# A change to a kernel

A Trainium2 kernel in raw Bass. Each change is traced through the code before it is run; then its result is given, and at the end why.

## The inputs

From the reference program:

~~~python
kernel_name = 'mk_gnn_preln_d2_gnn_r8_5d20ee'
~~~

The reference program's inputs, by name, type and shape:

~~~text
x: float32 [6250, 48]
src: int32 [200000]
dst: int32 [200000]
edge_attr_40: float32 [200000, 40]
edge_weight: float32 [200000]
node_type_119: int32 [6250]
node_vec: float32 [6250]
L0_gnn_Wq: float32 [4, 48, 48]
L0_gnn_gq: float32 [4, 48]
L0_gnn_bq: float32 [4, 48]
L0_gnn_Wk: float32 [4, 48, 48]
L0_gnn_gk: float32 [4, 48]
L0_gnn_bk: float32 [4, 48]
L0_gnn_Wm: float32 [4, 48, 48]
L0_gnn_Wu: float32 [4, 96, 48]
L0_gnn_go: float32 [4, 48]
L0_gnn_bo: float32 [4, 48]
L0_gnn_F1W: float32 [40, 48]
L0_gnn_F1b: float32 [48]
L0_gnn_F2W: float32 [48, 48]
L0_gnn_F2b: float32 [48]
L0_gnn_gn: float32 [48]
L0_gnn_bn: float32 [48]
L0_gnn_emb: float32 [119, 32]
L0_gnn_adapt: float32 [32, 32]
~~~

## The kernel

This version passes the check below. Parts that the changes do not touch are left out, as marked.

~~~python
from contextlib import ExitStack
import concourse.bass as bass
from concourse import mybir
F32, BF16, FP8, I32 = mybir.dt.float32, mybir.dt.bfloat16, mybir.dt.float8e4, mybir.dt.int32
ALU, ACT, AX = mybir.AluOpType, mybir.ActivationFunctionType, mybir.AxisListType
ds = bass.ds
N, E, H, RBF, L, G, NELEM = 6250, 200000, 48, 40, 4, 32, 119
CUT, KSTEP, ALPHA = 6.0, 5, 0.8
P = 128
NB = -(-N // P)
TAIL = N - (NB - 1) * P
NPAD = NB * P
# ... lines 13 to 18 left out
CELLS = NB * NB
GRID = CELLS * P
NOV = E // P
NX = NOV + CELLS
SPARE, ZERO = NX, NX + 1
XW = 49
F_SRC, F_DST, F_W, F_BS, F_BD, RW = XW, XW + 1, XW + 2, XW + 3, XW + 4, XW + 5
GC = 7
NG = NB // GC
# ... lines 28 to 32 left out
BIG = 1e30
HALF_PI = 1.5707963267948966
ENGINES = ("sync", "tensor", "vector", "scalar", "gpsimd")
def build(nc, x, src, dst, edge_attr_40, edge_weight, node_type_119, node_vec, Wq, gq, bq, Wk, gk, bk, Wm, Wu, go,
          bo, F1W, F1b, F2W, F2b, gn, bn, emb, adapt, out):
    REC = nc.dram_tensor("edge_records", (GRID + (NX + 2) * P, RW), F32)
# ... lines 39 to 49 stand in the diff
            return ctx.enter_context(nc.semaphore(name))
        order, turn, absorb = sem("order"), sem("turn"), sem("absorb")
        s_load, s_edges, s_pe, s_dve, s_rank, s_idx = (sem(n) for n in
            ("prep_load", "edge_loads", "prep_pe", "prep_dve", "rank_done", "slots_done"))
        s_asm = sem("records_assembled")
        s_scat = [sem(f"records_scattered_{k}") for k in range(10)]
# ... lines 56 to 61 stand in the diff
        gathered = Rows("cells_gathered", NG, "tensor")
        slotted = Rows("slots_filled", 3, "tensor")
        max_gathered = Rows("maxima_gathered", 1, "tensor")
        summed = Rows("cells_summed", NG, "tensor")
        dve_link = Rows("dve_link", NG, "vector")
        multiplied = Rows("scores_multiplied", NG, "vector")
# ... lines 68 to 113 left out
        adj_taken = Rows("gate_adjacency_taken", NG, "scalar")
# ... lines 115 to 123 left out
        hots_stored = [Rows(f"gate_hots_stored_{g}", 32, "sync") for g in range(NG)]
# ... lines 125 to 134 left out
        def sb(stack, name, shape, dt=F32):
            return stack.enter_context(nc.sbuf_tensor(name, shape, dt))
        X = sb(ctx, "X", [P, NB, H])
        HN = sb(ctx, "HN", [P, NB, H])
# ... lines 139 to 148 left out
        ident = sb(ctx, "ident", [P, P])
# ... lines 150 to 163 left out
        n_extra = sb(ctx, "n_extra", [1, 1], I32)
        n_all = sb(ctx, "n_all", [1, 1], I32)
# ... lines 166 to 170 left out
        def bank(b, n=1):
            return psum[:, b * 512:(b + n) * 512]
        with scope() as st:
            src_i, dst_i = sb(st, "src_i", [EP, ET], I32), sb(st, "dst_i", [EP, ET], I32)
            tmp_i = sb(st, "tmp_i", [EP, ET], I32)
# ... lines 176 to 181 left out
            cell_i = sb(st, "cell_i", [NB, 2, NB], I32)
# ... lines 183 to 193 left out
            slot_i = sb(st, "slot_i", [EP, 4, NS], I32)
# ... lines 195 to 197 left out
        with scope() as st:
            z_row = sb(st, "z_row", [NELEM, NPAD], I32)
# ... lines 200 to 203 left out
        with scope() as st:
# ... lines 205 to 207 left out
                HT = sb(s2, "HT", [H, NPAD])
# ... lines 209 to 211 left out
                ze_tab = sb(s2, "ze_tab", [P, NB, 2 * G])
            with scope() as s2:
                rec = sb(s2, "rec", [P, GC, RW])
                td_row = sb(s2, "td_row", [P, 3, DW], BF16)
                ts_row = sb(s2, "ts_row", [P, 3, KW], BF16)
# ... lines 217 to 223 stand in the diff
                gate = sb(s2, "gate", [P, GC, H])
                cw = sb(s2, "cw", [P, 3, GC])
                val = sb(s2, "val", [P, GC, KW])
                xk = sb(s2, "xk", [P, GC, KW])
                runmax = sb(s2, "runmax", [P, P])
# ... lines 229 to 231 left out
                ES = sb(s2, "ES", [P, 2, 1])
                V1 = sb(s2, "V1", [P, 1, KW])
                pick = sb(s2, "pick", [1, 4], I32)
                copied = sb(s2, "copied", [P, RW])
            with scope() as s2:
# ... lines 237 to 243 stand in the diff
                src_g = sb(s2, "src_g", [P, GC, G])
                pairs = sb(s2, "pairs", [P, GC, G])
                pair_sum = sb(s2, "pair_sum", [P, GC])
                gates = sb(s2, "gates", [P, 2, GC, H])
                angle = sb(s2, "angle", [P, NB])
# ... lines 249 to 254 left out
                same = sb(s2, "same", [P, 2, GC, P], FP8)
# ... lines 256 to 258 left out
            with scope() as s2:
                hs_t = sb(s2, "hs_t", [P, 2, NG, GC, P], FP8)
                hd_t = sb(s2, "hd_t", [P, 2, NG, GC, P], FP8)
                hs = sb(s2, "hs", [P, 2, NG, GC, P], FP8)
# ... lines 263 to 275 left out
            with scope() as s2:
                bad = sb(s2, "bad", [NB, 4, NB])
                bad_i = sb(s2, "bad_i", [NB, 3, NB], I32)
                hi_hot = sb(s2, "hi_hot", [NB, NB, P], BF16)
                lo_hot = sb(s2, "lo_hot", [NB, NB, 32], BF16)
                lo_ids = sb(s2, "lo_ids", [NB, NB, 2, 32], BF16)
                list_f = sb(s2, "list_f", [P, 4, 32])
# ... lines 283 to 296 stand in the diff
            count = [0]
            def serial(steps, wait_last=False):
                for who, fn, inc in steps:
                    if who == name:
                        e.wait_ge(order, count[0])
                        fn(e).then_inc(order, inc)
                    count[0] += inc
            def barrier():
                for who in ENGINES:
                    if who == name:
                        e.wait_ge(order, count[0])
                        e.drain().then_inc(order, 1)
                    count[0] += 1
                e.wait_ge(order, count[0])
# ... lines 311 to 329 left out
            def in_turn(steps):
                off = 0
                for who, fn, inc in steps:
                    if who == name:
                        e.wait_ge(turn, e.snap(turns, min_val=1, max_val=1 << 29) + off)
                        e.sem_inc(absorb, 1)
                        fn(e).then_inc(turn, inc)
                    off += inc
                e.reg_add(turns, turns, off)
# ... lines 339 to 341 left out
            def sy(fn): return ("sync", fn, 16)
            def po(fn): return ("gpsimd", fn, 1)
            def v(fn): return ("vector", fn, 1)
            def a(fn): return ("scalar", fn, 1)
            def t(fn): return ("tensor", fn, 1)
            def many(fns):
                def run(e):
                    for f in fns:
                        last = f(e)
                    return last
                return run
            def bc(ap, shape):
                return ap.broadcast_to(shape)
            def load_all():
                flat = lambda w: w.rearrange("l h -> (l h)").partition_broadcast(P)
                vec = lambda w: w.partition_broadcast(P)
                col = lambda w: w.rearrange("(h o) -> h o", o=1)
                x_main = x[0:(NB - 1) * P, :].rearrange("(b p) h -> p b h", p=P)
                steps = [
                    v(lambda e: e.memset(X[:, :, :], 0.0)),
# ... lines 362 to 401 left out
            def count_cells():
# ... lines 403 to 427 left out
                if name == "vector":
                    e.tensor_scalar(iota_f[:, :], iota_f[:, :], 1.0, None, ALU.subtract).then_inc(s_hdve, 1)
                    e.wait_ge(s_hdve, 1)
                    for g in range(groups):
# ... lines 432 to 435 left out
                        e.tensor_tensor(one_bd[:, g % 2], iota49(HG), bd_f[:, c0:c0 + HG].unsqueeze(2).broadcast_to([EP, HG, NB]), ALU.is_equal).then_inc(s_hdve, 1)
# ... lines 437 to 473 left out
            def extra_count(held, most):
                e.wait_ge(order, count[0])
                e.sem_inc(absorb, 1)
                return e.value_load(held[0:1, 0:1], min_val=0, max_val=most)
            def fill_extra():
                barrier()
# ... lines 480 to 484 left out
                barrier()
            def place_edges():
# ... lines 487 to 578 left out
                barrier()
                serial([v(lambda e: e.tensor_scalar(iota_f[:, :], iota_f[:, :], 1.0, None, ALU.add))])
            def wide(ap, w=H):
                return ap.unsqueeze(2).broadcast_to([P, NB, w])
# ... lines 583 to 601 left out
            def split(parts, of, rest):
                return [
                    a(lambda e: e.copy(parts[0], of)),
                    v(lambda e: e.tensor_tensor(rest, of, parts[0], ALU.subtract)),
                    a(lambda e: e.copy(parts[1], rest)),
                    v(lambda e: e.tensor_tensor(parts[2], rest, parts[1], ALU.subtract)),
                ]
# ... lines 609 to 618 left out
            def per_block(to, width, products):
                fit = 512 // width
                steps = []
                for b0 in range(0, NB, 8 * fit):
                    n = min(8 * fit, NB - b0)
                    spot = lambda k: bank(k // fit)[:, (k % fit) * width:(k % fit + 1) * width]
# ... lines 625 to 687 left out
            def layer_update(l):
# ... lines 689 to 702 left out
                steps += [
# ... lines 704 to 707 left out
                    v(lambda e: e.tensor_tensor(W1[:, :, 0:H], W2[:, :, 0:H], HN[:, :, :], ALU.add)),
                    *normalise(HN[:, :, :], W1[:, :, 0:H], W2[:, :, 0:H], LP[:, 4, l, :], LP[:, 5, l, :]),
                ]
                serial(steps)
            def bd_of(bd, k, n=1):
                return slice(bd + k, bd + k + n) if isinstance(bd, int) else ds(bd, n)
            def build_one_hots(n, ohg):
                spots = bank(0, 2)
                where = lambda f: rec[:, 0:n, f:f + 1].broadcast_to([P, n, P])
                iotas = iota_f[:, :].unsqueeze(1).broadcast_to([P, n, P])
                flip = lambda of: t(many([lambda e, c=c: e.matmul(spots[:, c * P:(c + 1) * P], of[:, c, :], ident8[:, :], start=True, stop=True) for c in range(n)]))
                take = lambda k: a(lambda e: e.activation(ohg[:, k, 0:n, :], spots[:, 0:n * P].rearrange("p (c e) -> p c e", c=n), ACT.Copy, saturate=False))
                return [
                    v(lambda e: e.tensor_tensor(ohg[:, 2, 0:n, :], iotas, where(F_SRC), ALU.is_equal, saturate=False)),
                    v(lambda e: e.tensor_tensor(oh_d[:, 0:n, :], iotas, where(F_DST), ALU.is_equal, saturate=False)),
                    flip(ohg[:, 2, :, :]), take(0), flip(oh_d[:, :, :]), take(1),
                ]
            def gather(n, spot, hot, rows, width):
                return t(many([lambda e, c=c, k=k: e.matmul(spot(c), hot[:, c, :], rows(c, k)[:, 0:width], start=k == 0, stop=k == 2)
                               for c in range(n) for k in range(3)]))
            def stage_src(bs, w=KW):
                return v(lambda e: e.tensor_copy(ts_row[:, :, 0:w], TS[:, :, ds(bs, 1), 0:w].rearrange("p k o w -> p k (o w)")))
            def stage_dst(bd, w=DW):
                return v(lambda e: e.tensor_copy(td_row[:, :, 0:w], TD[:, :, ds(bd, 1), 0:w].rearrange("p k o w -> p k (o w)")))
            def dst_rows(bd):
                return (lambda c, k: TD[:, k, bd + c, :]) if isinstance(bd, int) else (lambda c, k: td_row[:, k, :])
            src_rows = lambda c, k: ts_row[:, k, :]
            def scatter(n, hots, vals, spot):
                return t(many([lambda e, c=c: e.matmul(spot, hots[:, c, :], vals[:, c, :], start=c == 0, stop=c == n - 1) for c in range(n)]))
# ... lines 737 to 740 left out
            def gate_values(n, ohg, bs, bd):
                both = range(0, n * P, 512)
                return [
                    t(many([lambda e, c=c: e.transpose(bank(0, 2)[0:RBF, c * P:(c + 1) * P], rec[:, c, 0:RBF], ident[:, :]) for c in range(n)])),
                    v(lambda e: e.tensor_copy(attrT[:, 0:n * P], bank(0, 2)[0:RBF, 0:n * P])),
                    t(many([lambda e, k=k: e.matmul(bank(0, 2)[0:H, k:min(k + 512, n * P)], F1[0:RBF, 0:H], attrT[:, k:min(k + 512, n * P)], start=True, stop=True)
                            for k in both])),
                    a(lambda e: e.activation(act1[:, 0:n * P], bank(0, 2)[0:H, 0:n * P], ACT.Silu, bias=F1B[:, 0:1])),
                    t(many([f for c in range(n) for f in (
                        lambda e, c=c: e.matmul(bank(5)[:, c * H:(c + 1) * H], act1[:, c * P:(c + 1) * P], F2[0:H, :], start=True, stop=False),
                        lambda e, c=c: e.matmul(bank(5)[:, c * H:(c + 1) * H], ones_row[:, :], F2B[:, :], start=False, stop=True))])),
                    gather(n, lambda c: d_spot(c)[:, 0:GW], ohg[:, 1], dst_rows(bd), GW),
                    gather(n, lambda c: q_spot(c)[:, 0:G], ohg[:, 0], src_rows, G),
                    a(lambda e: e.copy(src_e[:, 0:n, :], q_all(n, G))),
                    v(lambda e: e.tensor_tensor(src_e[:, 0:n, :], src_e[:, 0:n, :], d_all(n)[:, :, KW:GW], ALU.mult)),
                    v(lambda e: e.tensor_reduce(cw[:, 2, 0:n], src_e[:, 0:n, :], AX.X, ALU.add)),
                    v(lambda e: e.tensor_tensor(gate[:, 0:n, :], bank(5)[:, 0:n * H].rearrange("p (c h) -> p c h", h=H),
                                                cw[:, 2, 0:n].unsqueeze(2).broadcast_to([P, n, H]), ALU.add)),
# ... lines 759 to 764 left out
                    v(lambda e: e.tensor_tensor(val[:, 0:n, 0:H], gate[:, 0:n, :], cw[:, 0, 0:n].unsqueeze(2).broadcast_to([P, n, H]), ALU.mult)),
                    v(lambda e: e.tensor_copy(val[:, 0:n, H:KW], d_all(n)[:, :, H:KW])),
                    a(lambda e: e.copy(os32[:, 0:n, :], ohg[:, 2, 0:n, :])),
                    scatter(n, os32, val, bank(6)[:, 0:KW]),
                    v(lambda e: e.tensor_tensor(ACC[:, ds(bs, 1), :], ACC[:, ds(bs, 1), :], bank(6)[:, 0:KW].unsqueeze(1), ALU.add)),
                ]
            def degrees(n, bd):
                return [
# ... lines 773 to 786 stand in the diff
            def plain_chunk(j):
                in_turn([sy(lambda e: e.dma_start(rec[:, 0, :], rec_extra[ds(j, 1), :, :].rearrange("o p w -> (o p) w")))])
                in_turn_end()
            def listed_chunk(j):
                one = lambda k, most: e.value_load(pick[0:1, k:k + 1], min_val=0, max_val=most)
                in_turn([sy(lambda e: e.dma_start(pick[:, :], LIST[ds(j, 1), :]))])
                in_turn_end()
                b, c, to, of = one(0, NB - 1), one(1, NB - 1), one(2, SPARE), one(3, ZERO)
                in_turn([
                    sy(lambda e: e.dma_start(copied[:, :], rec_cells[ds(b, 1), :, ds(c, 1), :].rearrange("o p q w -> (o p q) w"))),
                    sy(lambda e: e.dma_start(rec_extra[ds(to, 1), :, :].rearrange("o p w -> (o p) w"), copied[:, :])),
                    sy(lambda e: e.dma_start(rec[:, 0, :], rec_extra[ds(of, 1), :, :].rearrange("o p w -> (o p) w"))),
                ])
                in_turn_end()
            def extra_chunks(body, held, most, take=plain_chunk):
                barrier()
                n = extra_count(held, most)
                with e.If(n > 0):
                    with e.Fori(0, n) as j:
                        take(j)
                        bs = e.value_load(rec[0:1, 0, F_BS:F_BS + 1].bitcast(I32), min_val=0, max_val=NB - 1)
                        bd = e.value_load(rec[0:1, 0, F_BD:F_BD + 1].bitcast(I32), min_val=0, max_val=NB - 1)
                        in_turn([(who, lambda e: e.drain(), 1) for who in ENGINES])
                        in_turn(body(bs, bd))
                    in_turn_end()
                barrier()
            def gate_row(b, p, now=True, then=True):
                sl = lambda r: slice(r, r + 1) if isinstance(r, int) else ds(r, 1)
# ... lines 815 to 817 left out
                cols = lambda k: slice(of(k) * GC, (of(k) + 1) * GC)
                wide_a, wide_b, wide_c = bank(0, 2), bank(2, 2), bank(4, 2)
# ... lines 820 to 831 left out
                def stages(plan):
                    for g in range(NG):
                        for lag, fn in plan:
                            if now if g - lag >= 0 else then:
                                fn(g - lag)
                if name == "sync":
                    if now:
                        of_row(recs_loaded, 16, back=1)
                        of_row(hidden, NG, back=2)
                        e.dma_start(recs_g[:, p, :, :].rearrange("p c w -> p (c w)"),
                                    rec_rows[sl(b), :, :].rearrange("o p w -> (o p) w")).then_inc(recs_loaded.sem, 16)
                    if then:
                        for g in range(NG):
                            of_row(dst_taken, g + 1, back=1)
# ... lines 846 to 853 stand in the diff
                if name == "tensor":
                    def flip_attr(k):
                        until_row(recs_loaded, k, 16)
                        until(activated, k - 1)
                        for c in range(GC):
                            last = e.transpose(wide_a[0:RBF, c * P:(c + 1) * P], recs_g[:, par(k), of(k) * GC + c, 0:RBF], ident[:, :])
                        last.then_inc(attr_flipped.sem, 1)
                    def flip_src(k):
                        until(hot_src, k)
                        until(same_taken, k - 1)
                        for c in range(GC):
                            last = e.matmul(wide_b[:, c * P:(c + 1) * P], hots[:, of(k), 2, c, :], ident8[:, :], start=True, stop=True)
# ... lines 866 to 877 left out
                    def make_adj(k):
                        until(src_taken, k)
                        for c in range(GC):
                            last = e.matmul(wide_b[:, c * P:(c + 1) * P], hots[:, of(k), 2, c, :], hots_dst[:, of(k), c, :], start=True, stop=True)
                        last.then_inc(adj_made.sem, 1)
                    def make_same(k):
                        until(adj_taken, k)
                        for c in range(GC):
                            last = e.matmul(wide_b[:, c * P:(c + 1) * P], hots[:, of(k), 0, c, :], hots[:, of(k), 0, c, :], start=True, stop=True)
# ... lines 887 to 902 left out
                    def look_up(k):
                        until_row(table_staged, k)
                        if now or k + 1 < 0:
# ... lines 906 to 923 left out
                if name == "vector":
# ... lines 925 to 927 left out
                    def make_hot(k):
# ... lines 929 to 931 left out
                        e.tensor_tensor(hots[:, of(k), 2, :, :], iota_f[:, :].unsqueeze(1).broadcast_to([P, GC, P]),
                                        recs_g[:, par(k), cols(k), F_SRC:F_SRC + 1].broadcast_to([P, GC, P]), ALU.is_equal, saturate=False).then_inc(hot_src.sem, 1)
                        e.tensor_tensor(hots_dst[:, of(k), :, :], iota_f[:, :].unsqueeze(1).broadcast_to([P, GC, P]),
                                        recs_g[:, par(k), cols(k), F_DST:F_DST + 1].broadcast_to([P, GC, P]), ALU.is_equal, saturate=False).then_inc(hot_dst.sem, 1)
# ... lines 936 to 950 left out
                    def make_values(k):
# ... lines 952 to 954 left out
                        e.tensor_reduce(pair_sum[:, :], pairs[:, :, :], AX.X, ALU.add).then_inc(pair_added.sem, 1)
# ... lines 956 to 958 left out
                        e.tensor_tensor(gates[:, 0, :, :], mlp, pair_sum[:, :].unsqueeze(2).broadcast_to([P, GC, H]), ALU.add).then_inc(mlp_taken.sem, 1)
# ... lines 960 to 964 left out
                        e.tensor_tensor(vals_g[:, of(k), :, 0:H], gates[:, 1, :, :], cutoff[:, par(k), cols(k)].unsqueeze(2).broadcast_to([P, GC, H]), ALU.mult).then_inc(valued.sem, 1)
                    def take_same(k):
                        until(same_made, k)
                        until(ranked, k - 2)
                        e.tensor_tensor(same[:, buf(k), :, :], wide_b[:, 0:GC * P].rearrange("p (c e) -> p c e", c=GC),
                                        before_e[:, :].unsqueeze(1).broadcast_to([P, GC, P]), ALU.mult, saturate=False).then_inc(same_taken.sem, 1)
                    def take_ranks(k):
                        if of(k) == NG - 1:
# ... lines 973 to 976 left out
                            slot = iota_f[:, 0:KS].unsqueeze(1).broadcast_to([P, NB, KS])
                            e.tensor_tensor(slots_g[:, 0], slot, counted[:, 0:NB].unsqueeze(2).broadcast_to([P, NB, KS]), ALU.is_equal)
                            e.tensor_scalar(crowded[:, sl(b - 1), :], counted[:, NB:2 * NB].unsqueeze(1), float(KS + 1), None, ALU.is_gt)
                            e.tensor_tensor(slots_g[:, 1], slot, counted[:, NB:2 * NB].unsqueeze(2).broadcast_to([P, NB, KS]), ALU.is_ge).then_inc(slots_made.sem, 1)
                    def add_row(k):
                        if of(k) == NG - 1:
                            until(scattered, k)
                            e.tensor_reduce(sum_g[:, :], total.rearrange("p (k w) -> p w k", k=3), AX.X, ALU.add).then_inc(row_added.sem, 1)
                            of_row(row_added, 1, back=1)
                            e.tensor_tensor(ACC[:, sl(b - 1), :], ACC[:, sl(b - 1), :], sum_g[:, :].unsqueeze(1), ALU.add)
                    stages([(0, angles), (2, take_same), (1, take_attr), (4, take_ranks), (3, make_values), (0, make_hot), (5, add_row), (1, cut)])
                if name == "scalar":
# ... lines 989 to 992 left out
                    def take_hot(j, flipped, taken, at):
                        def take(k):
                            until(flipped, k)
                            of_row(hots_stored[of(k)], 32, back=1 - k // NG)
                            e.activation(hots[:, of(k), j, :, :], at[:, 0:GC * P].rearrange("p (c e) -> p c e", c=GC), ACT.Copy, saturate=False).then_inc(taken.sem, 1)
# ... lines 998 to 1000 left out
                        until(looked_up, k - 2)
                        e.activation(act_t[0:H, buf(k), :], wide_a[0:H, 0:GC * P], ACT.Silu, bias=F1B[:, 0:1]).then_inc(activated.sem, 1)
                    def copy_src(k):
                        until(looked_up, k)
                        until(pair_made, k - 1)
# ... lines 1006 to 1012 stand in the diff
                        e.copy(vals3_g[:, of(k), :, 0, :], vals_g[:, of(k), :, :]).then_inc(first_part.sem, 1)
                    def second(k):
                        until(first_rest, k)
                        e.copy(vals3_g[:, of(k), :, 1, :], vals_g[:, of(k), :, :]).then_inc(second_part.sem, 1)
                    stages([(3, copy_src), (1, take_hot(0, src_flipped, src_taken, wide_b)), (1, activate), (3, first),
                            (1, take_hot(1, dst_flipped, dst_taken, wide_c)), (3, second), (1, take_adj), (0, wave_of)])
                if name == "gpsimd":
                    def stage_table(k):
                        if of(k) == 0:
                            of_row(looked_up, NG, back=2)
                            e.tensor_copy(table_g[:, p, :, :], TS[:, :, sl(b), 0:G].rearrange("p k o w -> p k (o w)")).then_inc(table_staged.sem, 1)
                    def rest(k):
                        until(first_part, k)
                        e.tensor_tensor(vals_g[:, of(k), :, :], vals_g[:, of(k), :, :], vals3_g[:, of(k), :, 0, :], ALU.subtract).then_inc(first_rest.sem, 1)
                    def third(k):
                        until(second_part, k)
                        e.tensor_tensor(vals3_g[:, of(k), :, 2, :], vals_g[:, of(k), :, :], vals3_g[:, of(k), :, 1, :], ALU.subtract).then_inc(third_part.sem, 1)
                    stages([(0, stage_table), (3, rest), (3, third)])
                if now:
                    e.reg_add(row, row, 1)
            def gate_pass():
                serial([v(lambda e: e.memset(act_t[:, :, :], 1.0)), v(lambda e: e.memset(attr_t[:, :, :], 1.0)),
                        v(lambda e: e.tensor_scalar(before_e[:, :], iota_f[:, :], 1.0, part_f[:, 0:1], ALU.subtract, ALU.is_gt))])
                barrier()
                gate_row(0, 0, then=False)
# ... lines 1038 to 1040 left out
                gate_row(NB, 1, now=False)
                if name == "sync":
                    for g in range(NG):
                        of_row(hots_stored[g], 32, back=1)
# ... lines 1045 to 1047 left out
                extra_chunks(lambda bs, bd: [stage_src(bs, G), stage_dst(bd, GW), *build_one_hots(1, oh[:, 0]), *degrees(1, bd), *gate_values(1, oh[:, 0], bs, bd)],
                             n_all, NX, listed_chunk)
            def list_extra():
                barrier()
                is_bad, before, spot, spare = (bad[:, k] for k in range(4))
                spot_i, hi_i, lo_i = (bad_i[:, k] for k in range(3))
                place, early, to, of = (list_f[:, k] for k in range(4))
                at = lambda ap, n: ap.unsqueeze(2).broadcast_to([NB, NB, n])
                count_to = lambda n: iota_f[0:NB, 0:n].unsqueeze(1).broadcast_to([NB, NB, n])
                serial([
                    t(many([lambda e, b=b: e.matmul(bank(0)[0:NB, b:b + 1], crowded[:, b, :], ones16[:, :], start=True, stop=True) for b in range(NB)])),
                    v(lambda e: e.tensor_scalar(is_bad, bank(0)[0:NB, 0:NB], 0.5, None, ALU.is_gt)),
                    v(lambda e: e.tensor_tensor_scan(before, is_bad, is_bad, 0.0, ALU.add, ALU.bypass)),
                    v(lambda e: e.tensor_scalar(spare, iota_f[0:NB, 0:NB], 1.0, part_f[0:NB, 0:1], ALU.subtract, ALU.is_gt)),
                    t(lambda e: e.matmul(bank(1)[0:NB, 0:1], spare, before[:, NB - 1:NB], start=True, stop=True)),
                    t(lambda e: e.matmul(bank(2)[0:1, 0:1], ones_f[0:NB, 0:1], before[:, NB - 1:NB], start=True, stop=True)),
                    v(lambda e: e.tensor_scalar(n_all[0:1, 0:1], bank(2)[0:1, 0:1], extra_f[0:1, 0:1], None, ALU.add)),
                    v(lambda e: e.tensor_scalar(spot, before, bank(1)[0:NB, 0:1], extra_f[0:NB, 0:1], ALU.add, ALU.add)),
                    v(lambda e: e.tensor_tensor(spot, spot, is_bad, ALU.mult)),
                    v(lambda e: e.tensor_scalar(spot_i, spot, 1.0, None, ALU.subtract)),
# ... lines 1068 to 1071 left out
                    v(lambda e: e.tensor_scalar(spare, iota_f[0:NB, 0:NB], 1.0, None, ALU.subtract)),
                    v(lambda e: e.tensor_tensor(hi_hot[:, :, :], count_to(P), at(is_bad, P), ALU.is_equal)),
                    v(lambda e: e.tensor_tensor(lo_hot[:, :, :], count_to(32), at(before, 32), ALU.is_equal)),
                    v(lambda e: e.tensor_tensor(lo_ids[:, :, 0, :], lo_hot[:, :, :], at(spare, 32), ALU.mult)),
                    v(lambda e: e.tensor_scalar(lo_ids[:, :, 1, :], lo_hot[:, :, :], part_f[0:NB, 0:1], None, ALU.mult)),
                    t(many([lambda e, b=b: e.matmul(bank(3)[:, 0:64], hi_hot[:, b, :], lo_ids[:, b, :, :].rearrange("p k i -> p (k i)"),
# ... lines 1078 to 1138 left out
            def attention_row(b, p, rows=range(4), ahead=True):
                sl = lambda r: slice(r, r + 1) if isinstance(r, int) else ds(r, 1)
# ... lines 1141 to 1273 left out
                if name == "vector":
# ... lines 1275 to 1285 left out
                    def score_cells(g):
                        if 0 in rows:
                            e.wait_ge(multiplied.sem, nth(multiplied, g + 1))
                            e.tensor_reduce(score[:, p, cols(g), 0], xks[:, 1], AX.X, ALU.add).then_inc(scored.sem, 1)
                    def cut_scores(h, back=0):
# ... lines 1291 to 1296 left out
                        e.tensor_tensor(score[:, w, part, 1], score[:, w, part, 0], score_high[:, w, part, 0], ALU.subtract).then_inc(score_rest.sem, 1)
                        e.wait_ge(score_rest.sem, nth(score_rest, h + 1, back))
                        e.sem_inc(absorb, 1)
                        e.tensor_tensor(score[:, w, part, 2], score[:, w, part, 1], score_high[:, w, part, 1], ALU.subtract).then_inc(sliced.sem, 1)
                    def add_slots(i, back):
                        if back in rows:
# ... lines 1303 to 1305 left out
                            e.tensor_reduce(slot_sum[:, 3 * GC * KS * i:3 * GC * KS * i + n], bank(6)[:, 0:3 * n].rearrange("p (s j) -> p s j", j=3),
                                            AX.X, ALU.add).then_inc(slots_added.sem, 1)
                    def take_max(back):
                        if back in rows:
                            e.wait_ge(slots_added.sem, nth(slots_added, 3, back))
                            e.sem_inc(absorb, 1)
                            e.tensor_reduce(top[:, 3:4], slot_sum[:, :], AX.X, ALU.max).then_inc(topped.sem, 1)
                            e.wait_ge(topped.sem, nth(topped, 1, back))
                            e.sem_inc(absorb, 1)
                            e.tensor_tensor(top[:, 0:1], top[:, 3:4], SMAX[:, sl(b - back)], ALU.max).then_inc(topped.sem, 1)
                    def fold_max(back):
                        if back in rows:
                            e.wait_ge(max_gathered.sem, nth(max_gathered, 1, back))
                            e.sem_inc(absorb, 1)
                            e.tensor_reduce(edge_top[:, 0, :], bank(6)[:, 0:3 * NB].rearrange("p (c k) -> p c k", k=3), AX.X, ALU.add).then_inc(folded.sem, 1)
                    def add_row(back):
                        if back in rows:
# ... lines 1323 to 1326 left out
                            e.tensor_reduce(row_sum[:, :], bank(7)[:, 0:3 * KW].rearrange("p (k w) -> p w k", k=3), AX.X, ALU.add).then_inc(added.sem, 1)
# ... lines 1328 to 1354 left out
                if name == "scalar":
                    def carry(g):
                        if 0 in rows:
# ... lines 1358 to 1361 left out
                            e.copy(carry_h[:, p, cols(g), 0:H], Dall(g)[:, :, KW:DW]).then_inc(carried.sem, 1)
# ... lines 1363 to 1394 left out
                if name == "gpsimd":
                    def stage_next():
                        if ahead:
                            e.wait_ge(gathered.sem, nth(gathered, NG, 1))
                            e.sem_inc(absorb, 1)
                            e.tensor_copy(ts2[:, q, :, :], TS[:, :, sl(b + 1), :].rearrange("p k o w -> p k (o w)")).then_inc(staged.sem, 1)
                    def place(i, back=0):
# ... lines 1402 to 1411 left out
                        e.tensor_tensor(placed_s[:, trio(i), :, :], slots[:, w, 0, trio(i), :].unsqueeze(3).broadcast_to([P, n, KS, 3]),
                                        score_high[:, w, trio(i), :].unsqueeze(2).broadcast_to([P, n, KS, 3]), ALU.mult).then_inc(placed.sem, 1)
                    def less(g, back):
                        if back in rows:
                            e.wait_ge(scaled.sem, nth(scaled, g + 1, back))
                            e.sem_inc(absorb, 1)
                            e.tensor_tensor(vals[:, cols(g), 1, :], vals[:, cols(g), 0, :], val_high[:, cols(g), 0, :], ALU.subtract).then_inc(less_high.sem, 1)
                    def finish(g, back):
                        if back in rows:
                            e.wait_ge(less_high.sem, nth(less_high, g + 1, back))
                            e.sem_inc(absorb, 1)
                            e.tensor_tensor(vals[:, cols(g), 2, :], vals[:, cols(g), 1, :], val_high[:, cols(g), 1, :], ALU.subtract).then_inc(weighted.sem, 1)
                    def part_top(back):
# ... lines 1425 to 1428 left out
                        e.tensor_tensor(top[:, 1:2], top[:, 0:1], top_high[:, 0:1], ALU.subtract).then_inc(parted.sem, 1)
# ... lines 1430 to 1432 left out
                        e.tensor_tensor(top[:, 2:3], top[:, 1:2], top_high[:, 1:2], ALU.subtract).then_inc(parted.sem, 1)
                    def bound(back):
# ... lines 1435 to 1438 left out
                        e.tensor_tensor(edge_top[:, 1, :], score[:, par(back), :, 0], edge_top[:, 0, :], ALU.subtract).then_inc(bounded.sem, 1)
# ... lines 1440 to 1444 left out
                    def keep_row(back):
                        if back in rows:
                            e.wait_ge(added.sem, nth(added, 1, back))
                            e.sem_inc(absorb, 1)
                            e.tensor_tensor(ACC[:, sl(b - back), :], ACC[:, sl(b - back), :], row_sum[:, :].unsqueeze(1), ALU.add).then_inc(row_kept.sem, 1)
# ... lines 1450 to 1473 left out
            def at_row(r):
                return slice(r, r + 1) if isinstance(r, int) else ds(r, 1)
# ... lines 1476 to 1481 left out
            def load_hots(r, to, part, done, groups=range(NG)):
                g0, g1 = groups[0], groups[-1] + 1
                e.dma_start(to[:, g0:g1].rearrange("p g c e -> p g (c e)").bitcast(F32),
                            OHD[at_row(r), g0:g1, :, part * GC * P // 4:(part + 1) * GC * P // 4].rearrange("o g p w -> p (o g) w")).then_inc(done, 16)
            def attention_pass():
                extra_chunks(extra_max, n_all, NX)
                serial([v(lambda e: e.memset(carry_h[:, :, :, H:KW], 1.0))])
# ... lines 1489 to 1503 left out
                attention_row(NB - 2, 1)
                attention_row(NB - 1, 0, ahead=False)
                for j in range(3):
                    past_end[0] = j
                    attention_row(NB + j, 1 - j % 2, range(j + 1, 4), ahead=False)
# ... lines 1509 to 1514 stand in the diff
                    v(lambda e: e.tensor_scalar(HN[:, :, :], HN[:, :, :], 0.0, None, ALU.max)),
# ... lines 1516 to 1541 stand in the diff
                        in_turn([(who, lambda e: e.drain(), 1) for who in ENGINES])
                        in_turn(spread_extra(bs, bd))
# ... lines 1544 to 1579 stand in the diff
                    sy(lambda e: e.dma_start(out[0:(NB - 1) * P, :].rearrange("(b p) h -> p b h", p=P), X[:, 0:NB - 1, :])),
                    sy(lambda e: e.dma_start(out[(NB - 1) * P:N, :], X[0:TAIL, NB - 1, :])),
                ])
            load_all()
            count_cells()
            fill_extra()
# ... lines 1586 to 1595 left out
            for k in range(KSTEP):
                spread_step(k)
            store()
            e.wait_ge(order, count[0])
# ... lines 1600 to 1604 left out
def kernel(x, src, dst, edge_attr_40, edge_weight, node_type_119, node_vec, L0_gnn_Wq, L0_gnn_gq, L0_gnn_bq, L0_gnn_Wk,
# ... lines 1606 to 1619 left out
    args = {name: nc.dram_tensor(f"in_{name}", a.shape, mybir.dt.from_np(a.dtype), kind="ExternalInput").ap()
            for name, a in arrays.items()}
    out = nc.dram_tensor("out", (N, H), F32, kind="ExternalOutput").ap()
# ... lines 1623 to 1625 left out
~~~

## The check

Each version is built for the chip and then run in the instruction-level simulator with its race detector on. The run must end, and the outputs must be finite and agree with the reference within bounds. A version can fail by a data race, a semaphore race, a deadlock, NaN or inf, wrong values, a read of memory that it has not written, or a refusal by the build. The simulator fills memory that was never written with NaN and refuses most reads of bytes that still belong to an earlier tile.

## Change 1, to the kernel above

~~~diff
--- before.py
+++ after.py
@@ -39,11 +39,10 @@
     OHD = nc.dram_tensor("one_hots", (NB, NG, P, 3 * GC * P // 4), F32)
     SLOT = nc.dram_tensor("slots_of_edges", (NB, P, 2 * NB * KS), BF16)
     LIST = nc.dram_tensor("extra_list", (P * 32, 4), I32)
-    ADJ = nc.dram_tensor("adjacency", (NB, P, NB * P), BF16)
+    ADJ = nc.dram_tensor("adjacency", (NG, P, NB, GC * P // 4), F32)
     rec_rows = REC[0:GRID, :].rearrange("(b p c) w -> b p (c w)", p=P, c=NB)
     rec_cells = REC[0:GRID, :].rearrange("(b p c) w -> b p c w", p=P, c=NB)
     rec_extra = REC[GRID:GRID + (NX + 2) * P, :].rearrange("(j p) w -> j p w", p=P)
-    adj_groups = ADJ[:, :, :].rearrange("b s e -> s b e")
     ctx = ExitStack()
     with ctx:
         def sem(name):
@@ -56,6 +55,7 @@
         s_hpe, s_hdve = sem("hist_pe"), sem("hist_dve")
         s_aload = [sem(f"adj_loaded_{k}") for k in range(2)]
         s_apes, s_afold = sem("adj_multiplied"), sem("adj_folded")
+        s_mixed, s_high, s_low, s_parts = (sem(n) for n in ("nodes_mixed", "node_high_parts", "node_low_parts", "node_parts_done"))
         class Rows:
             def __init__(self, name, each, owner):
                 self.sem, self.each, self.owner = sem(name), each, owner
@@ -217,7 +217,6 @@
                 oh = sb(s2, "oh", [P, NG, 3, GC, P], FP8)
                 oh_d = sb(s2, "oh_d", [P, GC, P], FP8)
                 os32 = sb(s2, "os32", [P, GC, P])
-                adj_out = sb(s2, "adj_out", [P, GC, P], BF16)
                 attrT = sb(s2, "attrT", [RBF, GC * P])
                 act1 = sb(s2, "act1", [H, GC * P])
                 src_e = sb(s2, "src_e", [P, GC, G])
@@ -237,7 +236,7 @@
                 recs_g = sb(s2, "recs_g", [P, 2, NB, RW])
                 hots = sb(s2, "hots", [P, NG, 3, GC, P], FP8)
                 hots_dst = sb(s2, "hots_dst", [P, NG, GC, P], FP8)
-                adjs = sb(s2, "adjs", [P, NG, GC, P], BF16)
+                adjs = sb(s2, "adjs", [P, NG, GC, P], FP8)
                 attr_t = sb(s2, "attr_t", [P, 2, GC * P])
                 act_t = sb(s2, "act_t", [P, 2, GC * P])
                 table_g = sb(s2, "table_g", [P, 2, 3, G], BF16)
@@ -283,14 +282,21 @@
                 list_i = sb(s2, "list_i", [P, 32, 4], I32)
                 list_n = sb(s2, "list_n", [P, 32], I32)
         with scope() as st:
-            AJ = sb(st, "AJ", [P, 2, NB, 4 * P], BF16)
+            AJ = sb(st, "AJ", [P, 2, NB, GC * P], FP8)
             dinv = sb(st, "dinv", [P, NB])
+            shrink = sb(st, "shrink", [P, NB])
+            own = sb(st, "own", [P, NB, H])
             g_f = sb(st, "g_f", [P, NB, H])
+            g_x = sb(st, "g_x", [P, NB, H])
             g_r = sb(st, "g_r", [P, NB, H])
-            g3 = sb(st, "g3", [P, NB, 3, H], BF16)
+            g3 = sb(st, "g3", [P, 2, NB, 3, H], BF16)
             mm = sb(st, "mm", [P, NB, H])
+            pick_l = sb(st, "pick_l", [P, 4], I32)
+            listed = sb(st, "listed", [P, 1])
+            count_l = sb(st, "count_l", [P, P])
+            count8_l = sb(st, "count8_l", [P, P], FP8)
             rec_l = sb(st, "rec_l", [P, RW])
-            ohs_l, ohd_l, ohsT_l = (sb(st, n, [P, P]) for n in ("ohs_l", "ohd_l", "ohsT_l"))
+            ohs_l, ohd_l = (sb(st, n, [P, P]) for n in ("ohs_l", "ohd_l"))
             val_l = sb(st, "val_l", [P, H])
         block = ctx.enter_context(nc.Block())
         def program(name, e):
@@ -773,14 +779,6 @@
                     t(many([lambda e, c=c: e.matmul(bank(7)[:, c:c + 1], oh_d[:, c, :], ones8[:, :], start=True, stop=True) for c in range(n)])),
                     v(lambda e: e.tensor_tensor(DEG[:, bd_of(bd, 0, n)], DEG[:, bd_of(bd, 0, n)], bank(7)[:, 0:n], ALU.add)),
                 ]
-            def adjacency(ohg, bs, g):
-                return [
-                    t(many([lambda e, c=c: e.matmul(bank(0, 2)[:, c * P:(c + 1) * P], ohg[:, 2, c, :], oh_d[:, c, :], start=True, stop=True) for c in range(GC)])),
-                    a(lambda e: e.copy(adj_out[:, :, :], bank(0, 2)[:, 0:GC * P].rearrange("p (c e) -> p c e", c=GC))),
-                    sy(lambda e: e.dma_start(ADJ[ds(bs, 1), :, g * GC * P:(g + 1) * GC * P].rearrange("o p w -> (o p) w"),
-                                             adj_out[:, :, :].rearrange("p c e -> p (c e)"))),
-                    sy(lambda e: e.dma_start(OHD[ds(bs, 1), g, :, :].rearrange("o p w -> (o p) w"), ohg.rearrange("p k c e -> p (k c e)").bitcast(F32))),
-                ]
             def load_rec(bs, g):
                 return sy(lambda e: e.dma_start(rec[:, :, :].rearrange("p c w -> p (c w)"),
                                                 rec_rows[ds(bs, 1), :, g * GC * RW:(g + 1) * GC * RW].rearrange("o p w -> (o p) w")))
@@ -846,8 +844,8 @@
                             e.dma_start(OHD[sl(b - 1), g, :, :].rearrange("o p w -> (o p) w"),
                                         hots[:, g].rearrange("p k c e -> p (k c e)").bitcast(F32)).then_inc(hots_stored[g].sem, 16)
                             of_row(adj_taken, g + 1, back=1)
-                            e.dma_start(ADJ[sl(b - 1), :, g * GC * P:(g + 1) * GC * P].rearrange("o p w -> (o p) w"),
-                                        adjs[:, g].rearrange("p c e -> p (c e)")).then_inc(hots_stored[g].sem, 16)
+                            e.dma_start(ADJ[g, :, sl(b - 1), :].rearrange("p o w -> p (o w)"),
+                                        adjs[:, g].rearrange("p c e -> p (c e)").bitcast(F32)).then_inc(hots_stored[g].sem, 16)
                         of_row(slots_made, 1, back=1)
                         e.dma_start(SLOT[sl(b - 1), :, :].rearrange("o p w -> (o p) w"),
                                     slots_g[:, :, :, :].rearrange("p f c k -> p (f c k)")).then_inc(slots_stored.sem, 16)
@@ -1006,7 +1004,7 @@
                         e.copy(src_g[:, :, :], looked[:, :, GW:GW + G]).then_inc(src_copied.sem, 1)
                     def take_adj(k):
                         until(adj_made, k)
-                        e.copy(adjs[:, of(k), :, :], wide_b[:, 0:GC * P].rearrange("p (c e) -> p c e", c=GC)).then_inc(adj_taken.sem, 1)
+                        e.activation(adjs[:, of(k), :, :], wide_b[:, 0:GC * P].rearrange("p (c e) -> p c e", c=GC), ACT.Copy, saturate=False).then_inc(adj_taken.sem, 1)
                     def first(k):
                         until(valued, k)
                         until(scattered, k - NG)
@@ -1509,6 +1507,10 @@
                 past_end[0] = 0
                 extra_chunks(extra_sum, n_extra, NOV)
             def spread_setup():
+                if name == "sync":
+                    e.wait_ge(order, count[0])
+                    for n in range(2):
+                        load_adjacency(n)
                 serial([
                     v(lambda e: e.tensor_tensor(X[:, :, :], X[:, :, :], HN[:, :, :], ALU.add)),
                     *normalise(HN[:, :, :], X[:, :, :], mm[:, :, :]),
@@ -1516,26 +1518,36 @@
                     a(lambda e: e.activation(STAT[:, 0, :], DEG[:, :], ACT.Sqrt)),
                     v(lambda e: e.reciprocal(dinv[:, :], STAT[:, 0, :])),
                     v(lambda e: e.tensor_tensor(g_f[:, :, :], HN[:, :, :], wide(dinv[:, :]), ALU.mult)),
+                    v(lambda e: e.tensor_scalar(shrink[:, :], dinv[:, :], 1.0 - ALPHA, None, ALU.mult)),
+                    v(lambda e: e.tensor_scalar(own[:, :, :], HN[:, :, :], ALPHA, None, ALU.mult)),
+                    v(lambda e: e.tensor_copy(g_x[:, :, :], g_f[:, :, :])),
+                    *split([g3[:, 0, :, j, :] for j in range(3)], g_f[:, :, :], g_r[:, :, :]),
                 ])
-            tiles = [(b, min(4, NB - b)) for b in range(0, NB, 4)]
+            TILES = KSTEP * NG
+            def load_adjacency(n):
+                if n >= 2:
+                    e.wait_ge(s_apes, n - 1)
+                e.dma_start(AJ[:, n % 2, :, :].rearrange("p b w -> p (b w)").bitcast(F32), ADJ[n % NG].rearrange("p b w -> p (b w)")).then_inc(s_aload[n % 2], 16)
             def spread_extra(bs, bd):
                 hot = lambda to, f: v(lambda e: e.tensor_tensor(to[:, :], iota_f[:, :], rec_l[:, f:f + 1].broadcast_to([P, P]), ALU.is_equal))
                 return [
                     hot(ohs_l, F_SRC), hot(ohd_l, F_DST),
-                    t(lambda e: e.transpose(bank(4)[:, 0:P], ohs_l[:, :], ident[:, :])),
-                    a(lambda e: e.copy(ohsT_l[:, :], bank(4)[:, 0:P])),
+                    v(lambda e: e.tensor_scalar(listed[:, :], pick_l[:, 3:4], float(ZERO), -1.0, ALU.is_equal, ALU.mult)),
+                    t(lambda e: e.matmul(bank(4)[:, 0:P], ohs_l[:, :], ohd_l[:, :], start=True, stop=True)),
+                    a(lambda e: e.copy(count_l[:, :], bank(4)[:, 0:P])),
+                    a(lambda e: e.activation(count8_l[:, :], bank(4)[:, 0:P], ACT.Copy, saturate=False)),
+                    v(lambda e: e.scalar_tensor_tensor(count_l[:, :], count8_l[:, :], listed[:, 0:1], count_l[:, :], ALU.mult, ALU.add)),
                     v(lambda e: e.tensor_copy(val_l[:, :], g_f[:, ds(bs, 1), :].rearrange("p o h -> p (o h)"))),
-                    t(lambda e: e.matmul(bank(5)[:, 0:H], ohsT_l[:, :], val_l[:, :], start=True, stop=True)),
-                    a(lambda e: e.copy(val_l[:, :], bank(5)[:, 0:H])),
-                    t(lambda e: e.matmul(bank(6)[:, 0:H], ohd_l[:, :], val_l[:, :], start=True, stop=True)),
-                    v(lambda e: e.tensor_tensor(mm[:, ds(bd, 1), :], mm[:, ds(bd, 1), :], bank(6)[:, 0:H].unsqueeze(1), ALU.add)),
+                    t(lambda e: e.matmul(bank(5)[:, 0:H], count_l[:, :], val_l[:, :], start=True, stop=True)),
+                    v(lambda e: e.tensor_tensor(g_x[:, ds(bd, 1), :], g_x[:, ds(bd, 1), :], bank(5)[:, 0:H].unsqueeze(1), ALU.add)),
                 ]
             def spread_extra_chunks():
                 barrier()
-                n = extra_count(n_extra, NOV)
+                n = extra_count(n_all, NX)
                 with e.If(n > 0):
                     with e.Fori(0, n) as j:
-                        in_turn([sy(lambda e: e.dma_start(rec_l[:, :], rec_extra[ds(j, 1), :, :].rearrange("o p w -> (o p) w")))])
+                        in_turn([sy(lambda e: e.dma_start(rec_l[:, :], rec_extra[ds(j, 1), :, :].rearrange("o p w -> (o p) w"))),
+                                 sy(lambda e: e.dma_start(pick_l[:, :], LIST[ds(j, 1), :].rearrange("o k -> (o k)").partition_broadcast(P)))])
                         in_turn_end()
                         bs = e.value_load(rec_l[0:1, F_BS:F_BS + 1].bitcast(I32), min_val=0, max_val=NB - 1)
                         bd = e.value_load(rec_l[0:1, F_BD:F_BD + 1].bitcast(I32), min_val=0, max_val=NB - 1)
@@ -1544,36 +1556,49 @@
                     in_turn_end()
                 barrier()
             def spread_step(k):
-                serial(split([g3[:, :, j, :] for j in range(3)], g_f[:, :, :], g_r[:, :, :]))
-                barrier()
-                for i, (b0, nb) in enumerate(tiles):
-                    n = k * len(tiles) + i
+                spread_extra_chunks()
+                now, then = k % 2, (k + 1) % 2
+                for g in range(NG):
+                    n = k * NG + g
+                    of_tile = slice(g * GC, (g + 1) * GC)
+                    spots = bank(4 * (n % 2), 4)
+                    some = lambda ap: ap.unsqueeze(2).broadcast_to([P, GC, H])
                     if name == "sync":
-                        if n >= 2:
-                            e.wait_ge(s_apes, n - 1)
-                        e.dma_start(AJ[:, n % 2, :, 0:nb * P], adj_groups[:, :, b0 * P:(b0 + nb) * P]).then_inc(s_aload[n % 2], 16)
+                        if n + 2 < TILES:
+                            load_adjacency(n + 2)
                     if name == "tensor":
                         e.wait_ge(s_aload[n % 2], 16 * (n // 2 + 1))
                         if n >= 2:
                             e.wait_ge(s_afold, n - 1)
-                        for c in range(nb):
-                            spot = bank(2 * (n % 2), 2)[:, c * 256:c * 256 + 3 * H]
+                        for c in range(GC):
                             for bs in range(NB):
-                                last = e.matmul(spot, AJ[:, n % 2, bs, c * P:(c + 1) * P], g3[:, bs, :, :].rearrange("p k h -> p (k h)"),
-                                                start=bs == 0, stop=bs == NB - 1)
+                                last = e.matmul(spots[:, c * 256:c * 256 + 3 * H], AJ[:, n % 2, bs, c * P:(c + 1) * P],
+                                                g3[:, now, bs, :, :].rearrange("p k h -> p (k h)"), start=bs == 0, stop=bs == NB - 1)
                         last.then_inc(s_apes, 1)
                     if name == "vector":
+                        m, g_t, rest = mm[:, of_tile, :], g_f[:, of_tile, :], g_r[:, of_tile, :]
                         e.wait_ge(s_apes, n + 1)
-                        spots = bank(2 * (n % 2), 2).rearrange("p (c w) -> p c w", w=256)[:, 0:nb, 0:3 * H]
-                        e.tensor_reduce(mm[:, b0:b0 + nb, :], spots.rearrange("p c (k h) -> p c h k", k=3), AX.X, ALU.add).then_inc(s_afold, 1)
-                spread_extra_chunks()
-                serial([
-                    v(lambda e: e.tensor_tensor(mm[:, :, :], mm[:, :, :], g_f[:, :, :], ALU.add)),
-                    v(lambda e: e.tensor_tensor(mm[:, :, :], mm[:, :, :], wide(dinv[:, :]), ALU.mult)),
-                    v(lambda e: e.tensor_scalar(mm[:, :, :], mm[:, :, :], 1.0 - ALPHA, None, ALU.mult)),
-                    v(lambda e: e.scalar_tensor_tensor(mm[:, :, :], HN[:, :, :], ALPHA, mm[:, :, :], ALU.mult, ALU.add)),
-                    v(lambda e: e.tensor_tensor(g_f[:, :, :], mm[:, :, :], wide(dinv[:, :]), ALU.mult)),
-                ])
+                        e.tensor_reduce(m, spots.rearrange("p (c w) -> p c w", w=256)[:, 0:GC, 0:3 * H].rearrange("p c (k h) -> p c h k", k=3),
+                                        AX.X, ALU.add).then_inc(s_afold, 1)
+                        e.wait_ge(s_afold, n + 1)
+                        e.tensor_tensor(m, m, g_x[:, of_tile, :], ALU.add).then_inc(s_mixed, 1)
+                        e.wait_ge(s_mixed, 4 * n + 1)
+                        e.tensor_tensor(m, m, some(shrink[:, of_tile]), ALU.mult).then_inc(s_mixed, 1)
+                        e.wait_ge(s_mixed, 4 * n + 2)
+                        e.tensor_tensor(m, m, own[:, of_tile, :], ALU.add).then_inc(s_mixed, 1)
+                        e.wait_ge(s_mixed, 4 * n + 3)
+                        e.tensor_tensor(g_t, m, some(dinv[:, of_tile]), ALU.mult).then_inc(s_mixed, 1)
+                        if k + 1 < KSTEP:
+                            e.wait_ge(s_high, n + 1)
+                            e.tensor_tensor(rest, g_t, g3[:, then, of_tile, 0, :], ALU.subtract).then_inc(s_parts, 1)
+                            e.wait_ge(s_low, n + 1)
+                            e.tensor_tensor(g3[:, then, of_tile, 2, :], rest, g3[:, then, of_tile, 1, :], ALU.subtract)
+                    if name == "scalar" and k + 1 < KSTEP:
+                        e.wait_ge(s_mixed, 4 * n + 4)
+                        e.copy(g3[:, then, of_tile, 0, :], g_f[:, of_tile, :]).then_inc(s_high, 1)
+                        e.copy(g_x[:, of_tile, :], g_f[:, of_tile, :])
+                        e.wait_ge(s_parts, n + 1)
+                        e.copy(g3[:, then, of_tile, 1, :], g_r[:, of_tile, :]).then_inc(s_low, 1)
             def store():
                 serial([
                     v(lambda e: e.tensor_tensor(X[:, :, :], X[:, :, :], mm[:, :, :], ALU.add)),
~~~

### Trace

1. The diff, in order.
   - ADJ becomes (NG, P, NB, 224) F32, and `adj_groups` goes.
   - Four semaphores are added: `s_mixed, s_high, s_low, s_parts`.
   - `adj_out` is dropped, and `adjs` becomes FP8.
   - The spread scope changes: AJ is FP8 [P,2,49,896] and g3 is doubled. New are shrink, own, g_x, pick_l, listed, count_l and count8_l. ohsT_l goes.
   - The helper `adjacency` is removed.
   - The ADJ store in `gate_row` is rewritten, and `take_adj` uses a Copy activation.
   - `spread_setup` prefetches two AJ tiles and makes shrink, own, g_x and the first g3.
   - `load_adjacency` is new.
   - `spread_extra` multiplies by counts in banks 4 and 5, and the chunk loop runs to `n_all` and loads `pick_l`.
   - `spread_step` is pipelined over 7 tiles with banks 4*(n%2) to +3.

2. ADJ store shapes. `adjs[:, g]` is 7*128 = 896 fp8 bytes, which is 224 F32 words. `ADJ[g, :, sl(b - 1), :]` is [P,1,224], flattened to 224. The load views `AJ[:, n % 2]` as 49*896/4 = 10976 words, and `ADJ[n % NG]` is [P,49,224] = 10976. Both agree, and one 43904-byte row per partition keeps the descriptor count small. Row b-1 is the source block and group g holds destination blocks 7g..7g+6, which is what `of_tile` uses.

3. Does the store still signal correctly? Both DMAs on `hots_stored[g]` add 16, matching the 32 in `Rows(..., 32, "sync")`. The ADJ store follows `of_row(adj_taken, g + 1, back=1)`. `gate_pass` ends with sync waiting on `hots_stored[g]` at 32 for the last row, before the barrier inside `extra_chunks`. The ADJ reads come much later, so DRAM is ordered.

4. `take_adj` writes FP8 to SBUF from `wide_b`, in the same form as `take_hot`, with the same wait and increment. Integers up to 16 are exact with three mantissa bits; a pair count can only exceed that in a dense cell. The correction for those is step 8.

5. Prefetch: may AJ overlay buffers of an earlier scope that are still in use? Sync runs `e.wait_ge(order, count[0])` first. Every earlier `serial` step waits for all increments before it, so reaching count[0] means the last step finished, including the vector work of `layer_update`. Attention work lies behind the drains of a `barrier`. No earlier reader can remain. `load_adjacency` and TILES are defined in `program` after `spread_setup` but before its call, so the names resolve.

6. AJ slot reuse. Tiles 0 and 1 load without a wait. In step 0, g=0 loads tile 2 after `s_apes` >= 1, so the reads of tile 0 are done. A middle trip, n=16, loads tile 18 after `s_apes` >= 17. The last load is tile 34, at n=32, after `s_apes` >= 33. Tensor waits 16*(n//2+1): 16 for tiles 0 and 1, 32 for tile 2, 288 for tile 34. Loads 2 and 4 share `s_aload[0]`, but load 4 is issued after `s_apes` >= 3, and tensor reached that only after seeing 32. Two DMAs therefore never mix on one semaphore, which answers the Trainium skill's warning on DMA about partial counts from two in flight.
   Could sync stall before a barrier? At g=6 it waits for tile 7k+6 of the same step, which tensor runs before that barrier. No cycle forms.

7. PSUM. Tile n uses 4 banks, and c=6 ends at 6*256+144 = 1680 of 2048 columns. Each column group lies inside a bank, two groups to a bank, finished one after another. The PSUM page of the Trainium skill says a first matmul clears the bits of the whole bank, not the data, so a finished neighbour survives. Before tile n, tensor waits `s_afold` >= n-1, i.e. the fold of tile n-2. Vector meanwhile reads the other four banks. Banks 4 and 5 in the extra chunks lie between two barriers, with every access in turn.

8. Extra chunks. `ohs_l` as stationary and `ohd_l` as moving gives counts [s,d]; `count_l` as stationary then gives [d,h], added to `g_x[bd]`. `pick_l[:, 3:4]` equal to ZERO yields listed = -1, so a listed cell contributes count minus count8, which is zero for exact counts. An overflow chunk yields listed = 0 and the full count. This fits `listed_chunk`, where `of` names the record used by the gate and `to` the copy in `rec_extra`; the lines filling LIST are partly left out.
   LIST has 4096 rows and NX is 1562+2401 = 3963, so j stays inside. `pick_l` is read only by vector under `turn`, after its DMA. The `scalar_tensor_tensor` on `count_l` mixes an fp8 and an fp32 SBUF tensor with a [P,1] scalar; all start at partition 0.

9. Formula. Old: ((A g + extra + g) * dinv * 0.2) + 0.8 HN. New: (fold + g_x) * shrink + own, with g_x = g_f plus extras. These agree. `g_x` is reset to g_f for each following step by `e.copy(g_x[:, of_tile, :], g_f[:, of_tile, :])`.

10. Vector chain for tile n: fold, `s_afold` >= n+1, then `s_mixed` waits 4n+1, 4n+2, 4n+3, with four increments per tile. For n=0 the waits are 1, 2, 3 and scalar waits 4; for n=27 they are 109, 110, 111 and 112. Each in-place read follows its producer's completion.
   Scalar overwrites `g_x[of_tile]` only after 4n+4, past vector's read. `rest` is written after `s_high` >= n+1; scalar reads it after `s_parts`; vector reads it again after `s_low` >= n+1, which implies its own write completed. These counters rise once per tile for n=0..27, and none is waited on in k=4. No mutual wait arises, since scalar needs only s_mixed and s_parts of the same tile.

11. g3 parity. Step k reads `now` and writes `then`. Can tensor still read the half being written? That half was read in step k-1, and both barriers in `spread_extra_chunks` separate the steps. The uncounted last writes (`g3` part 2 and `g_x`) are covered by the `e.drain()` in those barriers. The first g3 half comes from `split` in the serial list.

12. End. With the closing serial gone, is `mm` complete at `store`? Vector waits `s_mixed` >= 4n+3 before the final g_f write, so the last mm write finished before vector goes on; `store` reads mm on that same engine. Only the unused g_f write trails.

13. Space. AJ shrinks from 100352 to 87808 bytes. g3 grows by 14112, own and g_x by 9408 each, and the small tiles by a few hundred. Net growth is about 20.7 KB, for a scope of about 165 KB. X, HN and ACC add about 28 KB against roughly 208 KiB usable. The remaining persistent tensors are left out, so the total cannot be formed. The total of semaphores is likewise hidden.

14. Weighing: no value, order or count fault came out of the traced lines. The riskiest new access is the early AJ load over old buffers, closed by `e.wait_ge(order, count[0])`. What remains is hidden space in SBUF. The forecast is a pass.

Verdict before the run: it passes the check (chance of passing: 83 in 100).

### Result

The version passed the check. It also gave the right result on a Trainium2 chip.

## Why change 1 passed

A near version failed with a data race:

~~~text
RaceCondition: Single-core race (core 0)
WRITE(HT) without proper synchronization with prior op WRITE(AJ) that updates adj_loaded_0 to 16, but this WRITE only waited on adj_loaded_0 >= 0. The prior op is SDMA packets on HWDGE queue of SP (qSPDynamicHW) engines 0,1,2,3,4,5,6,7,8,9,10,11,12,13,14,15 (#2451 on engine 0).
Prior Instruction I-8058 :  SP DMACopy wait:S[order]>=1846 out=[dt.float32@AJ_set:[[21952, 128], [1, 10976]]] in=[dt.float32@adjacency_set:[[10976, 128], [1, 10976]]] queue=qSPDynamicHW mode=Copy oob_is_err=True cce_op=AluOpType.bypass single_packet=False ant_dge_precooked=True  update:S[adj_loaded_0]+=16
[cut]
~~~

From that version to this one:

~~~diff
--- before.py
+++ after.py
@@ -1508,4 +1508,8 @@
                 extra_chunks(extra_sum, n_extra, NOV)
             def spread_setup():
+                if name == "sync":
+                    e.wait_ge(order, count[0])
+                    for n in range(2):
+                        load_adjacency(n)
                 serial([
                     v(lambda e: e.tensor_tensor(X[:, :, :], X[:, :, :], HN[:, :, :], ALU.add)),
@@ -1520,7 +1524,4 @@
                     *split([g3[:, 0, :, j, :] for j in range(3)], g_f[:, :, :], g_r[:, :, :]),
                 ])
-                if name == "sync":
-                    for n in range(2):
-                        load_adjacency(n)
             TILES = KSTEP * NG
             def load_adjacency(n):
~~~

The place most easily broken is the early load into AJ, whose bytes lay under buffers of earlier scopes. `load_adjacency(n)` waits for nothing when n is 0 or 1, so the guard must stand outside it. Here sync first runs `e.wait_ge(order, count[0])`. The code's rule decides the case: in `serial` only the engine named by a step waits on `order`, while `count[0]` advances in every engine's program.

In the near version the two loads stood after the `serial` of `spread_setup`, with no wait. The printed steps there belong to vector and scalar, so that list held nothing back on sync, and passing it in the Python code ordered nothing. The message shows the load ready at `S[order]>=1846`, an older count (likely sync's last barrier), and a WRITE(HT) that had waited only on `adj_loaded_0 >= 0`. HT and AJ share bytes, so the prefetch could land while HT was still in use, likely in `layer_update`, whose lines are partly left out.

In this version `count[0]` covers every step before `spread_setup`. Each step waits for all earlier increments, so the last HT access has finished when the load issues. Issuing ahead of the setup `serial` gains overlap; the wait gives the safety. The version also gave the right result on the chip.

The trace in hindsight. Step 5 decided it: it asked whether AJ overlays buffers still in use and closed that with `e.wait_ge(order, count[0])`, the line missing from the near version. The result settles the doubts of step 13 on SBUF space and semaphores, and the legality of the mixed fp8 and fp32 operation in step 8. Step 8 rested on left-out lines that fill LIST, step 4 leaned on it for dense cells, and step 13 counted ACC's size although its declaration is left out.

To carry over. When a DMA prefetch into a reused buffer is moved or added, check that its issuing engine itself waits for the last access to the old buffer; a `serial` list with no step for that engine gives it no wait.
